# A change to a kernel

A Trainium2 kernel in raw Bass. Each change is traced through the code before it is run; then its result is given, and at the end why.

## The inputs

From the reference program:

~~~python
kernel_name = 'mk_gnn_resnorm_d4_gnn_r32_3aa79d'
~~~

The reference program's inputs, by name, type and shape:

~~~text
x: float32 [3125, 64]
src: int32 [103125]
dst: int32 [103125]
edge_type_8: int32 [103125]
L0_gnn_rel_weight: float32 [8, 4, 64, 64]
L0_gnn_attn_vec: float32 [8, 4, 64]
L0_gnn_rel_emb: float32 [8, 64]
L1_gnn_W: float32 [64, 64]
L1_gnn_b: float32 [64]
L2_gnn_weight: float32 [64, 64]
L2_gnn_bias: float32 [64]
~~~

## The kernel

This version passes the check below. Parts that the changes do not touch are left out, as marked.

~~~python
from contextlib import ExitStack
import concourse.bass as bass
from concourse import mybir
P = 128
F32 = mybir.dt.float32
F16 = mybir.dt.float16
BF16 = mybir.dt.bfloat16
I32 = mybir.dt.int32
ALU = mybir.AluOpType
ACT = mybir.ActivationFunctionType
X = mybir.AxisListType.X
N, D = 3125, 64
E = 103125
R, H = 8, 4
NT = -(-N // P)
FULL = N // P
REST = N - FULL * P
NP = NT * P
# ... lines 19 to 21 left out
WIN = 8
WINS = -(-N // WIN)
BLOCKS = EP // P
PI, PC = 108, 4
ITEMS = PI * PC
COLS = 2 * ITEMS
CELLS = NT * WIN
CI, CC = 108, 12
CITEMS = CI * CC
STEP = 3
ROUND = 4 * STEP
SPAN = ROUND + 1
S = 4
STEPS = COLS // S
BODY = 8
# ... lines 37 to 47 left out
def wait(eng, sem, value):
    eng.wait_ge(sem, value)
    eng.nop(nofuse=True)
def chain(eng, sem, start=0):
    count = [start]
    def step(ins):
        count[0] += 1
        ins.then_inc(sem, 1)
        eng.wait_ge(sem, count[0])
# ... lines 57 to 62 stand in the diff
        return self
    def __exit__(self, *a):
        return self.ctx.__exit__(*a)
    def sb(self, name, shape, dt=F32):
        return self.ctx.enter_context(self.nc.sbuf_tensor(f"{self.name}_{name}", shape, dt))
# ... lines 68 to 76 stand in the diff
    eng.wait_ge(norm_ready, k)
    v(eng.tensor_scalar(t, t, 0.1, 1e-10, ALU.mult, ALU.max))
# ... lines 79 to 119 left out
        block = s.block()
        @block.gpsimd
        def _(pool):
            pool.memset(g.ident[:], 0.0).then_inc(filled, 1)
            pool.wait_ge(filled, 1)
            pool.affine_select(out=g.ident[:], in_=g.ident[:], compare_op=ALU.not_equal, fill=1.0, base=0,
                               pattern=[[-1, P]], channel_multiplier=1).then_inc(made, 1)
            pool.iota(g.count[:], [[1, P]], base=0, channel_multiplier=0,
                      allow_small_or_imprecise_dtypes=True).then_inc(made, 1)
            pool.iota(g.count_b[:], [[1, 2 * P]], base=0, channel_multiplier=0,
                      allow_small_or_imprecise_dtypes=True).then_inc(made, 1)
        @block.vector
        def _(dve):
            dve.wait_ge(made, 3)
            dve.tensor_copy(g.ident_b[:], g.ident[:]).then_inc(filled, 1)
            dve.tensor_copy(g.ident_h[:], g.ident[:]).then_inc(filled, 1)
            dve.memset(g.one[:], 1.0).then_inc(filled, 1)
            dve.wait_ge(filled, 4)
def stage_edges(nc, g, src, dst, et):
    with Scope(nc, "stage") as s:
        pad_dst, pad_zero = s.sb("pad_dst", [1, EP - E], I32), s.sb("pad_zero", [1, EP - E], I32)
        filled, stored, x_cleared = s.sem("filled"), s.sem("stored"), s.sem("x_cleared")
        block = s.block()
        @block.vector
        def _(dve):
            dve.memset(pad_dst[:], int(PAD_DST)).then_inc(filled, 1)
            dve.memset(pad_zero[:], 0).then_inc(filled, 1)
            dve.memset(g.x[:], 0.0).then_inc(x_cleared, 1)
        @block.sync
        def _(sp):
            row = lambda a: a.rearrange("(a n) -> a n", a=1)
            for flat, given in ((g.flat_src, src), (g.flat_dst, dst), (g.flat_et, et)):
                sp.dma_start(flat[0:E].rearrange("(a n) -> a n", a=125), given.rearrange("(a n) -> a n", a=125)).then_inc(stored, 16)
            sp.wait_ge(filled, 2)
            for flat, pad in ((g.flat_src, pad_zero), (g.flat_dst, pad_dst), (g.flat_et, pad_zero)):
                sp.dma_start(row(flat[E:EP]), pad[:]).then_inc(stored, 16)
            sp.wait_ge(x_cleared, 1)
            sp.dma_start(g.x[:, 0:FULL, :], g.x_in[0:FULL * P, :].rearrange("(t p) d -> p t d", p=P)).then_inc(stored, 16)
            sp.dma_start(g.x[0:REST, FULL, :], g.x_in[FULL * P:N, :]).then_inc(stored, 16)
            sp.wait_ge(stored, 8 * 16)
def walk(nc, g, s, name, row_len, lanes, cols, tile, tiles, unit):
# ... lines 161 to 172 left out
    with Scope(nc, f"{name}_walk") as w:
        loaded, counted, compared, summed, own = (w.sem(n) for n in ("loaded", "counted", "compared", "summed", "own"))
        block = w.block()
        @block.sync
        def _(sp):
            ends = g.flat_dst.rearrange("(a b n) -> a b n", a=lr, n=row_len)
            sp.dma_start(last[:], ends[:, :, row_len - 1], allow_slow_non_contiguous=True).then_inc(loaded, 16)
        @block.gpsimd
        def _(pool):
            pool.iota(edge[:], [[tile, tiles - 1]], base=tile, channel_multiplier=0,
                      allow_small_or_imprecise_dtypes=True).then_inc(counted, 1)
            pool.iota(number[:], [[lanes, cols]], base=0, channel_multiplier=1,
                      allow_small_or_imprecise_dtypes=True).then_inc(counted, 1)
        @block.tensor
        def _(pe):
            pe.wait_ge(compared, 1)
            for c in range(lc):
                m = pe.matmul(starts[:, 0:tiles - 1], g.ones_b[0:lr, :], below[:, c, :], start=(c == 0), stop=(c == lc - 1))
            m.then_inc(summed, 1)
# ... lines 192 to 215 left out
        block = w.block()
        @block.gpsimd
        def _(pool):
            for flat, out in zip(flats, outs):
                for c in range(cols):
                    pool.indirect_dma_start(
                        out=out[:, c, :], out_offset=None, in_=flat.rearrange("(r n) -> r n", n=row_len),
                        in_offset=bass.IndirectOffsetOnAxis(ap=row_int[:, c:c + 1], axis=0)).then_inc(landed, 16)
            pool.wait_ge(landed, 16 * len(flats) * cols)
        @block.sync
        def _(sp):
            sp.dma_start(tile_dram[0:lanes * cols].rearrange("(c p) -> p c", p=lanes), tile_int[:],
                         allow_slow_non_contiguous=True).then_inc(stored, 16)
            sp.wait_ge(stored, 16)
def items_layer0(nc, g):
    with Scope(nc, "it0") as s:
# ... lines 232 to 236 left out
        turned = [s.ps(f"turned{k}", [P, PC, P]) for k in range(2)]
        with Scope(nc, "it0b") as q:
            own, ready, turn, copied, stored = (q.sem(n) for n in ("own", "ready", "turn", "copied", "stored"))
# ... lines 240 to 277 left out
            def _(sp):
                sp.wait_ge(ready, 1)
                sp.dma_start(g.key_dram[1:1 + ITEMS * PAIR].rearrange("(c p n) -> p c n", c=PC, n=PAIR), key[:]).then_inc(stored, 16)
                ends = g.key_dram[0:2 + ITEMS * PAIR].rearrange("(a n) -> a n", a=1)
                sp.dma_start(ends[:, 0:1], guard[:, 0:1]).then_inc(stored, 16)
                sp.dma_start(ends[:, 1 + ITEMS * PAIR:2 + ITEMS * PAIR], guard[:, 1:2]).then_inc(stored, 16)
                sp.wait_ge(stored, 48)
def node_table(nc, g, attn_vec, xT, factor):
    with Scope(nc, "node") as s:
        av, avT = s.sb("av", [R * H, D]), s.sb("avT", [D, R * H])
        sq = s.sb("sq", [P, NT, D])
# ... lines 289 to 291 left out
        loaded, own, turn, turned, dots, table, stored, n2_ready, norm_ready, ratio_ready, log_ready = (
            s.sem(n) for n in ("loaded", "own", "turn", "turned", "dots", "table", "stored", "n2_ready", "norm_ready",
                               "ratio_ready", "log_ready"))
        block = s.block()
# ... lines 296 to 298 left out
        def _(sp):
            sp.dma_start(av[:], attn_vec.rearrange("r h d -> (r h) d")).then_inc(loaded, 16)
            sp.wait_ge(table, 1)
            sp.dma_start(g.node_dram.rearrange("(t p) d -> p t d", p=P), g.node[:]).then_inc(stored, 16)
            sp.wait_ge(stored, 16)
        @block.tensor
        def _(pe):
            pe.wait_ge(loaded, 16)
            pe.transpose(pv[0:D, 0:R * H], av[:], g.ident[0:R * H, 0:R * H]).then_inc(turn, 1)
            for n, q in enumerate(groups):
                if n >= 2:
                    pe.wait_ge(turned, n)
                for i in range(q, min(q + 4, NT)):
                    m = pe.transpose(px[n % 2][0:D, i - q, :], g.x[:, i, :], g.ident[:])
                m.then_inc(turn, 1)
            pe.wait_ge(turned, 1 + len(groups))
# ... lines 315 to 319 left out
        def _(act):
            atanh_ratio_scalar(act, n2[:], t[:], w1[:], n2_ready, norm_ready, ratio_ready, log_ready, 1)
        @block.vector
        def _(dve):
            v = chain(dve, own)
            dve.wait_ge(turn, 1)
            dve.tensor_copy(avT[:], pv[0:D, 0:R * H]).then_inc(turned, 1)
            for n, q in enumerate(groups):
                dve.wait_ge(turn, n + 2)
                k = min(4, NT - q)
                dve.tensor_copy(xT[:, q:q + k, :], px[n % 2][0:D, 0:k, :]).then_inc(turned, 1)
            v(dve.tensor_copy(g.node[:, :, 0:D], g.x[:]))
            v(dve.tensor_tensor(sq[:], g.x[:], g.x[:], ALU.mult))
            v(dve.tensor_reduce(n2[:], sq[:], X, ALU.add))
            v(dve.tensor_copy(g.node[:, :, D:D + 1], n2[:].unsqueeze(2)))
            dve.wait_ge(dots, 1)
            for b in range(2):
                k = min(half, NT - b * half)
                v(dve.tensor_copy(g.node[:, b * half:b * half + k, D + 1:NODE],
                                  pd[:, b, 0:k * R * H].rearrange("p (t c) -> p t c", t=k)))
            dve.sem_inc(table, 1)
            atanh_ratio_vector(v, dve, n2[:], t[:], w1[:], w2[:], factor[:], n2_ready, norm_ready, ratio_ready, log_ready, 1)
def message_table(nc, g, rel_weight, xT, factor):
# ... lines 343 to 353 stand in the diff
        def _(sp):
            sp.dma_start(w[:], rel_weight.rearrange("r h i o -> i r h o")).then_inc(loaded, 16)
            for i in range(NT):
                b = i % 2
                sp.wait_ge(row_ready, i + 1)
                sp.dma_start(g.msg_dram[i * P * R:(i + 1) * P * R, :].rearrange("(p r) c -> p (r c)", r=R),
                             row[:, b].rearrange("p a c -> p (a c)")).then_inc(row_stored[b], 16)
            sp.wait_ge(row_stored[0], 16 * ((NT + 1) // 2))
            sp.wait_ge(row_stored[1], 16 * (NT // 2))
        @block.tensor
        def _(pe):
# ... lines 365 to 371 stand in the diff
                m.then_inc(product, 1)
        @block.scalar
        def _(act):
            for i in range(NT):
# ... lines 376 to 383 stand in the diff
                act.activation(th[:, b], nrm[:, b], ACT.Tanh, scale=0.1).then_inc(tanh_done, 1)
        @block.vector
# ... lines 386 to 392 stand in the diff
                v(dve.tensor_reduce(m2[:, b], sq[:, b], X, ALU.add))
# ... lines 394 to 399 stand in the diff
                v(dve.tensor_scalar(u[:, b], u[:, b], 1e-06, 0.5, ALU.add, ALU.mult))
                v(dve.reciprocal(lam[:, b], u[:, b]))
                v(dve.reciprocal(coef[:, b], nrm[:, b]))
                v(dve.tensor_tensor(coef[:, b], coef[:, b], th[:, b], ALU.mult))
                v(dve.tensor_scalar(coef[:, b], coef[:, b], f, 10.0, ALU.mult, ALU.mult))
                v(dve.tensor_tensor(coef[:, b], coef[:, b], lam[:, b], ALU.mult))
# ... lines 406 to 412 stand in the diff
    c.first_round = first_round
    c.lane, c.cell = s.sb("lane", [P, 2, STEP, P], BF16), s.sb("cell", [P, 2, STEP, CELLS], BF16)
    c.off = s.sb("off", [P, STEP, P], BF16)
    c.cell_now, c.lane_now = s.sb("cell_now", [P, 2 * ROUND]), s.sb("lane_now", [P, 2 * ROUND])
    c.part = [s.ps(f"counts{k}", [P, 2, 512]) for k in range(2)]
    c.own, c.lane_own, c.lane_ready, c.cell_ready, c.part_ready, c.copied, c.flush_ready, c.flushed = (
        s.sem(n) for n in ("counts_own", "lane_own", "lane_ready", "cell_ready", "counts_ready", "counts_copied",
                           "flush_ready", "flushed"))
    return c
def counts_tensor(pe, c, step, k):
    wait(pe, c.cell_ready, step + 1)
    wait(pe, c.lane_ready, step + 1)
    for j in range(STEP):
        m = pe.matmul(c.part[k][:, j // 2, j % 2 * CELLS:(j % 2 + 1) * CELLS], c.lane[:, k, j, :], c.cell[:, k, j, :],
                      start=True, stop=True)
    m.then_inc(c.part_ready, 1)
# ... lines 429 to 435 stand in the diff
    for j in range(STEP):
        at = k * STEP + j
        m = act.activation(c.off[:, j, :], g.count_b[:, 0:P], ACT.Square, bias=c.lane_now[:, at:at + 1])
    m.then_inc(c.lane_own, 1)
    act.wait_ge(c.lane_own, 2 * k + 2)
    act.activation(c.lane[:, k % 2], c.off[:], ACT.Relu, bias=g.one[:], scale=-1.0).then_inc(c.lane_own, 1)
    act.wait_ge(c.lane_own, 2 * k + 3)
# ... lines 443 to 448 stand in the diff
        wait(act, c.flushed, r * 32 + 16 * q + 16)
        act.copy(g.windows[:, 1 - q, CELLS:].bitcast(F32), g.zeros[:])
    act.copy(g.got[:, k % 4, 0:2 * CELLS], c.part[k % 2][:, 0, 0:2 * CELLS])
    act.copy(g.got[:, k % 4, 2 * CELLS:], c.part[k % 2][:, 1, 0:CELLS]).then_inc(c.copied, 1)
def counts_sync(sp, g, c, last):
    rounds = CITEMS // ROUND // 2
    def flush(n, q, wait_for):
        wait_for(sp, c.flush_ready, n + 1)
        base = sp.value_load(g.base[0:1, bass.ds(n + c.first_round, 1)], min_val=0, max_val=WINS - 1)
# ... lines 458 to 460 left out
    with sp.Fori(0, rounds // 2) as r:
        for q in range(2):
            flush(r * 2 + q, q, wait)
    if last:
        flush(rounds, 0, lambda eng, sem, value: eng.wait_ge(sem, value))
def window_starts(nc, g, items):
    return nc.values_load_multi_w_load_instructions(
        g.starts[0:1, items], engines=[mybir.EngineType.DVE], min_val=0, max_val=ROUND * CELLS,
        skip_runtime_bounds_check_because="from one item to the next the window goes up by at most one")[1]
def counts_vector(nc, dve, g, c, r, k, meanwhile=lambda j: None):
    step, q, two, four = r * BODY + k, k // 4, k % 2, k % 4
    if k == 0:
        c.n = 1
        dve.tensor_copy(c.cell_now[:], g.cell_col[:, bass.ds((r * 2 + c.first_round) * ROUND, 2 * ROUND)]).then_inc(c.own, 1)
    if four == 0:
        c.at = window_starts(nc, g, bass.ds((r * 2 + q + c.first_round) * ROUND, ROUND))
    wait(dve, c.copied, step + 3)
    if four == 0:
        c.n += 1
        dve.tensor_copy(g.windows[:, q, 0:CELLS], g.windows[:, 1 - q, bass.ds(c.at[0], CELLS)]).then_inc(c.own, 1)
    for j in range(STEP):
        i = four * STEP + j
        dve.wait_ge(c.own, c.n)
        to = g.windows[:, q, bass.ds(c.at[i], CELLS)] if i else g.windows[:, q, 0:CELLS]
        c.n += 1
        dve.tensor_tensor(to, to, g.got[:, four, j * CELLS:(j + 1) * CELLS], ALU.add).then_inc(c.own, 1)
        at = k * STEP + j
# ... lines 488 to 498 left out
def counts_vector_last(nc, dve, g, c):
    dve.wait_ge(c.copied, STEPS + 4)
    at = window_starts(nc, g, slice(CITEMS, CITEMS + ROUND))
    dve.tensor_copy(g.windows[:, 0, 0:CELLS], g.windows[:, 1, bass.ds(at[0], CELLS)]).then_inc(c.own, 1)
    for i in range(ROUND):
        dve.wait_ge(c.own, i + 1)
        to = g.windows[:, 0, bass.ds(at[i], CELLS)] if i else g.windows[:, 0, 0:CELLS]
        j = i % STEP
# ... lines 507 to 532 stand in the diff
            step = r * BODY + k
            for free in slot_free:
                wait(pool, free, step + 1)
            if k % 4 == 0:
                pool.tensor_copy(idx[:, k // 4], cols[:, bass.ds(step * S, 4 * S)]).then_inc(idx_ready, 1)
                wait(pool, idx_ready, r * 2 + k // 4 + 1)
            for j in range(S):
                at = k % 4 * S + j
                pool.indirect_dma_start(
                    out=out[:, k % 4, j, :], out_offset=None, in_=table[:, :],
                    in_offset=bass.IndirectOffsetOnAxis(ap=idx[:, k // 4, at:at + 1], axis=0)).then_inc(landed[k % 4], 16)
def edge_products(nc, g, a):
    with Scope(nc, "prod") as s:
# ... lines 546 to 548 left out
        ohT = s.sb("ohT", [P, 2, S, P])
# ... lines 550 to 552 left out
        turned = [s.ps(f"turned{k}", [P, S, P], BF16) for k in range(2)]
        xd = [s.ps(f"xd{k}", [P, S, P]) for k in range(2)]
        landed = [s.sem(f"landed{k}") for k in range(4)]
        idx_ready, slot_free, oh_ready, turn, ohT_ready, xd_ready, sq_taken, own, primed = (
            s.sem(n) for n in ("idx_ready", "slot_free", "oh_ready", "turn", "ohT_ready", "xd_ready", "sq_taken", "own",
                               "primed"))
        tiles = s.sb("tiles", [1, ITEMS + 2], I32)
        c = counts_scope(g, s, 0)
        block = s.block()
        OWN = 8
        @block.sync
        def _(sp):
            sp.dma_start(tiles[:, 0:ITEMS], g.tile0_dram[0:ITEMS].rearrange("(a n) -> a n", a=1)).then_inc(primed, 16)
            sp.wait_ge(primed, 17)
            counts_sync(sp, g, c, False)
        @block.gpsimd
        def _(pool):
            gathers(pool, xs, g.node_dram, g.src_col, idx, idx_ready, (slot_free, sq_taken), landed)
# ... lines 571 to 604 stand in the diff
                    counts_scalar(act, g, c, r, k)
        @block.vector
        def _(dve):
            def one_hot(slot, cols):
                dve.tensor_tensor(oh[:, slot], g.count[:].unsqueeze(1).to_broadcast([P, S, P]),
# ... lines 610 to 623 stand in the diff
                    wait(dve, landed[four], r * 128 + (k // 4) * 64 + 64)
                    dve.wait_ge(own, base + 1)
                    picked = rel[:, two].unsqueeze(3).to_broadcast([P, S, R, H])
                    dve.tensor_tensor(ws[:, two].rearrange("p j (r h) -> p j r h", r=R),
                                      xs[:, four, :, D + 1:NODE].rearrange("p j (r h) -> p j r h", r=R), picked,
                                      ALU.mult).then_inc(own, 1)
                    wait(dve, xd_ready, step + 1)
                    dve.tensor_tensor(prod[:, two], xd[two][:, :, 0:D], xs[:, four, :, 0:D], ALU.mult).then_inc(own, 1)
                    dve.tensor_tensor(wd[:, two].rearrange("p j (r h) -> p j r h", r=R),
# ... lines 633 to 638 left out
                    dve.tensor_reduce(a.gram[:, cols], prod[:, two], X, ALU.add).then_inc(own, 1)
# ... lines 640 to 642 left out
                    dve.tensor_copy(a.d2[:, cols], xd[two][:, :, D]).then_inc(own, 1)
# ... lines 644 to 647 left out
def edge_weights(nc, g, a):
    with Scope(nc, "wts") as s:
        w0, w1, w2, w3 = (s.sb(n, [P, COLS]) for n in ("w0", "w1", "w2", "w3"))
        own, n2_ready, norm_ready, ratio_ready, log_ready = (
            s.sem(n) for n in ("own", "n2_ready", "norm_ready", "ratio_ready", "log_ready"))
        block = s.block()
        G, s2, d2 = a.gram[:], a.s2[:], a.d2[:]
        @block.scalar
        def _(act):
            atanh_ratio_scalar(act, G, w0[:], w1[:], n2_ready, norm_ready, ratio_ready, log_ready, 1)
# ... lines 658 to 685 left out
    with Scope(nc, "scan") as s:
# ... lines 687 to 693 left out
        turned = [s.ps(f"turned{k}", [P, 4, P]) for k in range(2)]
        pe_ends = s.ps("ends_turned", [P, 512])
        loaded, turn, taken, own, ends_ready, endsT, carry_ready, carried, ex_ready, back, backed = (
            s.sem(n) for n in ("loaded", "turn", "taken", "own", "ends_ready", "endsT", "carry_ready", "carried",
                               "ex_ready", "back", "backed"))
        block = s.block()
        @block.sync
        def _(sp):
            for d, k in enumerate((kp, kc, kn)):
                sp.dma_start(k[:], g.key_dram[d:d + PI * SEQ].rearrange("(q n) -> q n", n=SEQ)).then_inc(loaded, 16)
# ... lines 704 to 734 left out
        def _(act):
            act.wait_ge(carry_ready, 3)
            act.activation(sc[:], sc[:], ACT.Exp).then_inc(ex_ready, 1)
        @block.vector
        def _(dve):
# ... lines 740 to 753 left out
            for d, (brk, src, out) in enumerate(((kp, sc, fwd), (kn, fwd, bwd))):
                flip = (lambda t: t) if d == 0 else (lambda t: t[:, ::-1])
# ... lines 756 to 774 left out
            for h in range(H):
                for q in range(0, 8, 4):
                    dve.wait_ge(back, n + 1)
                    out = g.ex[:].rearrange("p (q m) h -> p m q h", m=8)[:, q:q + 4, :, h]
                    dve.tensor_copy(out, turned[n % 2][:, :, 0:PI]).then_inc(backed, 1)
                    n += 1
            dve.wait_ge(backed, n)
def edge_sums(nc, g):
    with Scope(nc, "sums") as s:
# ... lines 784 to 789 left out
        tiles = s.sb("tiles", [1, ITEMS + 4], I32)
        landed = [s.sem(f"landed{k}") for k in range(SLOTS)]
        idx_ready, val_ready, part_ready, primed, own, cleared = (
            s.sem(n) for n in ("idx_ready", "val_ready", "part_ready", "primed", "own", "cleared"))
        c = counts_scope(g, s, CITEMS // ROUND // 2)
        block = s.block()
        @block.sync
        def _(sp):
            sp.wait_ge(cleared, 1)
            sp.dma_start(tiles[:, 4:], g.tile0_dram[0:ITEMS].rearrange("(a n) -> a n", a=1)).then_inc(primed, 16)
            sp.wait_ge(primed, 16)
            counts_sync(sp, g, c, True)
        @block.scalar
        def _(act):
# ... lines 804 to 809 stand in the diff
            gathers(pool, msg, g.msg_dram, g.msg_col, idx, idx_ready, (val_ready,), landed)
        @block.tensor
        def _(pe):
            with pe.Fori(0, STEPS // 2) as r:
                for k in range(2):
                    wait(pe, val_ready, r * 2 + k + SLOTS + 1)
                    for j in range(2):
                        for h in range(2):
                            m = pe.matmul(part[k][:, j, 0:OUTC], oh[:, k, 2 * j + h, :], val[:, k, 2 * j + h, :],
                                          start=(h == 0), stop=(h == 1))
                    m.then_inc(part_ready, 1)
                    counts_tensor(pe, c, r * 2 + k, k)
        @block.vector
        def _(dve):
            def tiles_of(items):
                return nc.values_load_multi_w_load_instructions(
                    tiles[0:1, items], engines=[mybir.EngineType.DVE], min_val=0, max_val=NT - 1,
                    skip_runtime_bounds_check_because="an item's tile is a count of NT - 1 comparisons")[1]
# ... lines 828 to 832 left out
            dve.memset(tiles[:, 0:4], 0).then_inc(cleared, 1)
# ... lines 834 to 837 left out
            m.then_inc(cleared, 1)
            dve.wait_ge(cleared, 2)
# ... lines 840 to 842 left out
            with dve.Fori(0, STEPS // BODY) as r:
                for k in range(BODY):
                    step = r * BODY + k
                    cols = bass.ds(step * S, S)
                    h = k % 2
                    if k % 4 == 0:
                        at = tiles_of(bass.ds((r * BODY + k) * 2, 8))
# ... lines 850 to 862 left out
            at = tiles_of(slice(ITEMS, ITEMS + 4))
# ... lines 864 to 867 left out
def finish_layer0(nc, g):
    with Scope(nc, "fin0") as s:
        TH = NT * H
        sq = s.sb("sq", [P, NT, D])
        sq4 = s.sb("sq4", [P, NT, D])
        h_new = s.sb("h_new", [P, NT, D])
        inv, den, coef, n2, t, w1, w2, f = (s.sb(n, [P, NT, H]) for n in ("inv", "den", "coef", "n2", "t", "w1", "w2", "f"))
        a2, nrm, th = (s.sb(n, [P, NT]) for n in ("a2", "nrm", "th"))
        st = s.sb("st", [P, 2, NT])
        own, n2_ready, norm_ready, ratio_ready, log_ready, a2_ready, root, tanh_done, var_ready, root_ready, shrink_ready = (
            s.sem(n) for n in ("own", "n2_ready", "norm_ready", "ratio_ready", "log_ready", "a2_ready", "root",
                               "tanh_done", "var_ready", "root_ready", "shrink_ready"))
        block = s.block()
        heads = g.sums[:, :, 0:MSG].rearrange("p t (h c) -> p t h c", h=H)
        @block.scalar
        def _(act):
            atanh_ratio_scalar(act, n2[:], t[:], w1[:], n2_ready, norm_ready, ratio_ready, log_ready, 1)
            act.wait_ge(n2_ready, 2)
            act.activation(w1[:], n2[:], ACT.Sqrt).then_inc(shrink_ready, 1)
            act.wait_ge(a2_ready, 1)
            act.activation(nrm[:], a2[:], ACT.Sqrt).then_inc(root, 1)
            act.wait_ge(root, 1)
            act.activation(th[:], nrm[:], ACT.Tanh, scale=0.1).then_inc(tanh_done, 1)
            layer_norm_scalar(act, st, var_ready, root_ready, 1)
# ... lines 892 to 927 left out
def items_matrix(nc, g):
    with Scope(nc, "cmi") as q:
# ... lines 930 to 934 left out
        turned = [q.ps(f"turned{k}", [P, 4, P]) for k in range(2)]
        own, ready, turn, copied, cleared, loaded = (q.sem(n) for n in ("own", "ready", "turn", "copied", "cleared", "loaded"))
        block = q.block()
# ... lines 938 to 941 left out
        def _(sp):
            sp.wait_ge(cleared, 1)
            sp.dma_start(windows[:, ROUND:], g.tile1_dram[0:CITEMS].rearrange("(a n) -> a n", a=1)).then_inc(loaded, 16)
            sp.wait_ge(loaded, 16)
        @block.vector
        def _(dve):
# ... lines 948 to 964 left out
            dve.sem_inc(ready, 1)
            n = 0
            for col in (g.minus_lane_col, g.cell_col):
                for c in range(0, CC, 4):
                    n += 1
                    dve.wait_ge(turn, n)
                    dve.tensor_copy(col[:, c * CI:(c + 4) * CI].rearrange("p (c i) -> p c i", c=4),
                                    turned[(n - 1) % 2][:, :, 0:CI]).then_inc(copied, 1)
            dve.wait_ge(loaded, 16)
# ... lines 974 to 976 left out
            at, off = (a[:].rearrange("a (n i) -> a n i", i=ROUND) for a in (windows, offset))
# ... lines 978 to 981 left out
        def _(pe):
            pe.wait_ge(ready, 1)
            n = 0
            for arr in jobs:
                for c in range(0, CC, 4):
                    if n >= 2:
                        pe.wait_ge(copied, n - 1)
                    for j in range(4):
# ... lines 990 to 1014 stand in the diff
            v(dve.reciprocal(g.per_deg[:], m[:]))
            dve.wait_ge(root, 1)
            v(dve.reciprocal(m[:], r[:]))
            v(dve.scalar_tensor_tensor(g.root_deg[:], deg[:], 0.0, m[:], ALU.is_gt, ALU.mult))
# ... lines 1019 to 1024 stand in the diff
        feat = s.sb("feat", [P, NT, D])
# ... lines 1026 to 1048 stand in the diff
                sp.dma_start(w[:], w_dram[:, :]).then_inc(loaded, 16)
                sp.dma_start(bias[:], b_dram.rearrange("(a n) -> a n", a=1).to_broadcast([P, D])).then_inc(loaded, 16)
                sp.wait_ge(loaded, 32)
            if out is not None:
                sp.wait_ge(stored, 1)
                sp.dma_start(out[0:FULL * P, :].rearrange("(t p) d -> p t d", p=P), g.x[:, 0:FULL, :]).then_inc(loaded, 16)
                sp.dma_start(out[FULL * P:N, :], g.x[0:REST, FULL, :]).then_inc(loaded, 16)
                sp.wait_ge(loaded, 32)
# ... lines 1057 to 1069 stand in the diff
            pe.wait_ge(ready, 1)
            for n, q in enumerate(groups):
                k = min(4, NT - q)
# ... lines 1073 to 1076 left out
                m.then_inc(turn, 1)
                pe.wait_ge(turned, n + 1)
                for i in range(k):
                    m = pe.matmul(pw[:, i, :], xT[:, i, :], w[:], start=True, stop=True)
                m.then_inc(turn, 1)
        def times_w_vector(dve, out):
            for n, q in enumerate(groups):
                k = min(4, NT - q)
                dve.wait_ge(turn, 2 * n + 1)
                dve.tensor_copy(xT[:, 0:k, :], px[0:D, 0:k, :]).then_inc(turned, 1)
                dve.wait_ge(turn, 2 * n + 2)
# ... lines 1088 to 1090 left out
        def _(pe):
# ... lines 1092 to 1095 left out
            if not reverse:
                for j in range(NT):
                    if j >= 2:
                        pe.wait_ge(taken, j - 1)
                    for i in range(NT):
                        m = pe.matmul(pc[j % 2][:, 0:3 * D], g.matrix[:, j * P:(j + 1) * P, i],
# ... lines 1102 to 1124 stand in the diff
            if has_w and not pre:
                times_w_tensor(pe, agg)
        @block.vector
        def _(dve):
            v = chain(dve, own)
            if pre:
                dve.sem_inc(ready, 1)
# ... lines 1132 to 1135 left out
            for b in range(3):
                v(dve.tensor_copy(parts[:, :, b, :], feat[:]))
                if b < 2:
# ... lines 1139 to 1144 stand in the diff
            v(dve.tensor_tensor(agg[:], agg[:], bc(scale_out), ALU.mult))
            if has_w and not pre:
                dve.sem_inc(ready, 1)
                times_w_vector(dve, agg)
            if has_w:
                v(dve.tensor_tensor(agg[:], agg[:], bias[:].unsqueeze(1).to_broadcast([P, NT, D]), ALU.add))
# ... lines 1151 to 1158 left out
def build(nc, x, src, dst, edge_type_8, rel_weight, attn_vec, rel_emb, W1, b1, W2, b2, out):
# ... lines 1160 to 1166 left out
    g.matrix_dram = dram("matrix", [P, WINS - 1 + ROUND, CELLS], F16)
    g.tile0_dram, g.tile1_dram = dram("tiles0", [ITEMS], I32), dram("tiles1", [CITEMS], I32)
    with Scope(nc, "g") as s:
        g.ident, g.ident_b, g.ident_h = s.sb("ident", [P, P]), s.sb("ident_b", [P, P], BF16), s.sb("ident_h", [P, P], F16)
        g.count, g.one, g.ones_b = s.sb("count", [P, P]), s.sb("one", [P, 1]), s.sb("ones_b", [P, P], BF16)
# ... lines 1172 to 1177 left out
        items = Scope(nc, "items")
        g.minus_lane_col, g.cell_col = items.sb("minus_lane_col", [P, CITEMS]), items.sb("cell_col", [P, CITEMS])
        g.starts, g.base = items.sb("starts", [1, CITEMS + ROUND], I32), items.sb("base", [1, CITEMS // ROUND + 1], I32)
        g.windows, g.got = items.sb("windows", [P, 2, SPAN * CELLS], F16), items.sb("got", [P, 4, STEP * CELLS], F16)
        g.zeros = items.sb("zeros", [P, ROUND * CELLS // 2])
# ... lines 1183 to 1189 stand in the diff
                g.node = n0.sb("node", [P, NT, NODE])
                with Scope(nc, "l0t") as t0:
                    xT, factor = t0.sb("xT", [D, NT, P]), t0.sb("factor", [P, NT])
                    node_table(nc, g, attn_vec, xT, factor)
                    message_table(nc, g, rel_weight, xT, factor)
                with Scope(nc, "l0a") as a0:
                    a = Shared()
                    a.s2, a.d2, a.gram = (a0.sb(n, [P, COLS]) for n in ("s2", "d2", "gram"))
                    a.ps, a.pd = a0.sb("ps", [P, COLS, H]), a0.sb("pd", [P, COLS, H])
                    edge_products(nc, g, a)
                    edge_weights(nc, g, a)
            g.sums = l0.sb("sums", [P, NT, OUTC])
# ... lines 1202 to 1212 stand in the diff
            graph_layer(nc, g, "mean3", False, False, g.per_deg[:, deg_out], g.per_deg[:, deg_in], None, None, False, out)
_INS = ["x", "src", "dst", "edge_type_8", "L0_gnn_rel_weight", "L0_gnn_attn_vec", "L0_gnn_rel_emb", "L1_gnn_W",
        "L1_gnn_b", "L2_gnn_weight", "L2_gnn_bias"]
def kernel(**inputs):
# ... lines 1217 to 1222 left out
    for name in _INS:
        a = _np.ascontiguousarray(inputs[name])
        arrays[f"in_{name}"] = a
        args.append(nc.dram_tensor(f"in_{name}", a.shape, _mybir.dt.from_np(a.dtype), kind="ExternalInput").ap())
    args.append(nc.dram_tensor("out_0", (N, D), F32, kind="ExternalOutput").ap())
# ... lines 1228 to 1230 left out
~~~

## The check

Each version is built for the chip and then run in the instruction-level simulator with its race detector on. The run must end, and the outputs must be finite and agree with the reference within bounds. A version can fail by a data race, a semaphore race, a deadlock, NaN or inf, wrong values, a read of memory that it has not written, or a refusal by the build. The simulator fills memory that was never written with NaN and refuses most reads of bytes that still belong to an earlier tile. The race detector takes semaphore waits and drains, with what follows from them, as order. Queue order serves between TensorE's matmuls and transposes, except in the row-tile case below; on another engine it does not order a compute instruction's write after an earlier compute instruction's read, whatever the distance. It also counts as data races, when nothing orders them, two engines on one PSUM bank and 32-partition quadrant, reads included; two matmuls from different row tiles of one tiling mode into one bank and quadrant; and two Pool instructions in which different Q7 cores both read or both write the same 16 partitions, the cores being counted from each operand's start partition. A wait on an engine's compute instruction covers its earlier compute instructions. Most reads of SBUF or PSUM bytes last written under another tensor's name are refused, padding included.

## Change 1, to the kernel above

~~~diff
--- before.py
+++ after.py
@@ -57,6 +57,7 @@
         return ins
     return step
 class Scope:
+    used = []
     def __init__(self, nc, name):
         self.nc, self.name, self.ctx = nc, name, ExitStack()
     def __enter__(self):
@@ -68,9 +69,15 @@
     def ps(self, name, shape, dt=F32):
         return self.ctx.enter_context(self.nc.psum_tensor(f"{self.name}_{name}", shape, dt))
     def sem(self, name):
-        return self.ctx.enter_context(self.nc.semaphore(f"{self.name}_{name}"))
+        handle = self.nc.alloc_semaphore(name=f"{self.name}_{name}")
+        self.ctx.callback(Scope.used.append, handle)
+        return handle
     def block(self):
         return self.ctx.enter_context(self.nc.Block())
+def clear_used_semaphores(nc):
+    nc.clear_and_free_semaphores(list(Scope.used))
+    Scope.used.clear()
+    nc.all_engine_barrier()
 def atanh_ratio_vector(v, eng, n2, t, w1, w2, out, n2_ready, norm_ready, ratio_ready, log_ready, k):
     v(eng.tensor_scalar(n2, n2, 1e-20, None, ALU.max))
     eng.sem_inc(n2_ready, 1)
@@ -343,11 +350,11 @@
     with Scope(nc, "msg") as s:
         w = s.sb("w", [D, R, H, D])
         m2, nrm, th, u, lam, coef = (s.sb(n, [P, 2, R * H]) for n in ("m2", "nrm", "th", "u", "lam", "coef"))
-        sq = s.sb("sq", [P, 2, R * H, D])
+        sq, m = s.sb("sq", [P, 2, R * H, D]), s.sb("m", [P, 2, R * H, D])
         row = s.sb("row", [P, 2, R * H, HEAD])
         pm = [s.ps(f"pm{k}", [P, R * H, D]) for k in range(2)]
-        loaded, own, product, squared, m2_ready, root, tanh_done, row_ready = (
-            s.sem(n) for n in ("loaded", "own", "product", "squared", "m2_ready", "root", "tanh_done", "row_ready"))
+        loaded, own, product, squared, moved, m2_ready, root, tanh_done, row_ready = (
+            s.sem(n) for n in ("loaded", "own", "product", "squared", "moved", "m2_ready", "root", "tanh_done", "row_ready"))
         row_stored = [s.sem(f"row_stored{b}") for b in range(2)]
         block = s.block()
         @block.sync
@@ -365,7 +372,7 @@
             pe.wait_ge(loaded, 16)
             for i in range(NT):
                 if i >= 2:
-                    pe.wait_ge(row_ready, i - 1)
+                    pe.wait_ge(moved, i - 1)
                 for q in range(R // 2):
                     m = pe.matmul(pm[i % 2][:, q * 2 * H:(q + 1) * 2 * H, :].rearrange("p a d -> p (a d)"), xT[:, i, :],
                                   w[:, 2 * q:2 * q + 2].rearrange("i r h o -> i (r h o)"), start=True, stop=True)
@@ -376,8 +383,11 @@
                 b = i % 2
                 act.wait_ge(product, i + 1)
                 if i >= 2:
+                    act.wait_ge(m2_ready, i - 1)
+                act.activation(sq[:, b], pm[b][:], ACT.Square).then_inc(squared, 1)
+                if i >= 2:
                     act.wait_ge(row_ready, i - 1)
-                act.activation(sq[:, b], pm[b][:], ACT.Square).then_inc(squared, 1)
+                act.copy(m[:, b], pm[b][:]).then_inc(moved, 1)
                 act.wait_ge(m2_ready, i + 1)
                 act.activation(nrm[:, b], m2[:, b], ACT.Sqrt).then_inc(root, 1)
                 act.wait_ge(root, i + 1)
@@ -386,7 +396,7 @@
         def _(dve):
             v = chain(dve, own)
             v(dve.memset(row[:, :, :, D + 1:HEAD], 1.0))
-            for i in range(NT):
+            def norms(i):
                 b = i % 2
                 f = factor[:, i:i + 1]
                 dve.wait_ge(squared, i + 1)
@@ -394,6 +404,12 @@
                 v(dve.tensor_scalar(m2[:, b], m2[:, b], f, f, ALU.mult, ALU.mult))
                 v(dve.tensor_scalar(m2[:, b], m2[:, b], 1e-20, None, ALU.max))
                 dve.sem_inc(m2_ready, 1)
+            norms(0)
+            for i in range(NT):
+                b = i % 2
+                f = factor[:, i:i + 1]
+                if i + 1 < NT:
+                    norms(i + 1)
                 dve.wait_ge(tanh_done, i + 1)
                 v(dve.tensor_tensor(u[:, b], th[:, b], th[:, b], ALU.mult))
                 v(dve.tensor_scalar(u[:, b], u[:, b], -1.0, 1.0, ALU.mult, ALU.add))
@@ -406,7 +422,7 @@
                 if i >= 2:
                     dve.wait_ge(row_stored[b], 16 * (i // 2))
                 v(dve.tensor_copy(row[:, b, :, D:D + 1], lam[:, b].unsqueeze(2)))
-                v(dve.tensor_tensor(row[:, b, :, 0:D], pm[b][:], coef[:, b].unsqueeze(2).to_broadcast([P, R * H, D]), ALU.mult))
+                v(dve.tensor_tensor(row[:, b, :, 0:D], m[:, b], coef[:, b].unsqueeze(2).to_broadcast([P, R * H, D]), ALU.mult))
                 dve.sem_inc(row_ready, 1)
 def counts_scope(g, s, first_round):
     c = Shared()
@@ -429,7 +445,7 @@
 def counts_scalar_prime(act, c):
     act.sem_inc(c.copied, 4)
     act.sem_inc(c.flushed, 16)
-def counts_scalar(act, g, c, r, k):
+def lanes_scalar(act, g, c, r, k):
     if k == 0:
         act.copy(c.lane_now[:], g.minus_lane_col[:, bass.ds((r * 2 + c.first_round) * ROUND, 2 * ROUND)]).then_inc(c.lane_own, 1)
         act.wait_ge(c.lane_own, 1)
@@ -443,6 +459,7 @@
     act.sem_inc(c.lane_ready, 1)
     if k == BODY - 1:
         act.sem_clear(c.lane_own)
+def counts_scalar(act, g, c, r, k):
     wait(act, c.part_ready, r * BODY + k + 1)
     if k % 4 == 2:
         q = k // 4
@@ -507,26 +524,6 @@
         dve.tensor_tensor(to, to, g.got[:, i // STEP, j * CELLS:(j + 1) * CELLS], ALU.add).then_inc(c.own, 1)
     dve.wait_ge(c.own, ROUND + 1)
     dve.sem_inc(c.flush_ready, 1)
-def load_matrix(nc, g):
-    with Scope(nc, "load") as s:
-        loaded, cleared = s.sem("loaded"), s.sem("cleared")
-        block = s.block()
-        cuts = [WINS * k // 8 for k in range(9)]
-        def load(eng, which):
-            for k in which:
-                eng.dma_start(g.matrix[:, cuts[k] * WIN:cuts[k + 1] * WIN].rearrange("p n t -> p (n t)"),
-                              g.matrix_dram[:, cuts[k]:cuts[k + 1], :].rearrange("p w c -> p (w c)")).then_inc(loaded, 16)
-            eng.wait_ge(loaded, 16 * 8)
-        @block.vector
-        def _(dve):
-            dve.memset(g.matrix[:, WINS * WIN:], 0.0).then_inc(cleared, 1)
-            dve.wait_ge(cleared, 1)
-        @block.sync
-        def _(sp):
-            load(sp, range(0, 4))
-        @block.scalar
-        def _(act):
-            load(act, range(4, 8))
 def gathers(pool, out, table, cols, idx, idx_ready, slot_free, landed):
     with pool.Fori(0, STEPS // BODY) as r:
         for k in range(BODY):
@@ -571,34 +568,47 @@
         @block.tensor
         def _(pe):
             pe.wait_ge(primed, 17)
-            def targets(step, slot, wait_for):
-                wait_for(pe, oh_ready, step + 1)
+            def turn_one_hots(slot):
                 for j in range(S):
                     m = pe.transpose(turned[slot][:, j, :], oh[:, slot, j, :], g.ident_b[:])
                 m.then_inc(turn, 1)
-                wait_for(pe, ohT_ready, step + 1)
+            def targets(slot, at):
                 for j in range(2):
-                    tile = pe.value_load(tiles[0:1, bass.ds(step * 2 + j, 1)], min_val=0, max_val=NT - 1)
                     for h in range(2):
                         m = pe.matmul(xd[slot][:, 2 * j + h, 0:NODE], ohT[:, slot, 2 * j + h, :],
-                                      g.node[:, bass.ds(tile, 1), :].rearrange("p a d -> p (a d)"), start=True, stop=True)
+                                      g.node[:, bass.ds(at[j], 1), :].rearrange("p a d -> p (a d)"), start=True, stop=True)
                 m.then_inc(xd_ready, 1)
-            targets(0, 0, lambda eng, sem, value: eng.wait_ge(sem, value))
+            def tiles_of(items):
+                return nc.values_load_multi_w_load_instructions(
+                    tiles[0:1, items], engines=[mybir.EngineType.PE], min_val=0, max_val=NT - 1,
+                    skip_runtime_bounds_check_because="an item's tile is a count of NT - 1 comparisons")[1]
+            for k in range(2):
+                pe.wait_ge(oh_ready, k + 1)
+                turn_one_hots(k)
+            pe.wait_ge(ohT_ready, 1)
+            targets(0, tiles_of(slice(0, 2)))
             with pe.Fori(0, STEPS // 2) as r:
+                at = tiles_of(bass.ds(r * 4 + 2, 4))
                 for k in range(2):
-                    targets(r * 2 + k + 1, 1 - k, wait)
-                    counts_tensor(pe, c, r * 2 + k, k)
+                    step = r * 2 + k
+                    wait(pe, oh_ready, step + 3)
+                    turn_one_hots(k)
+                    wait(pe, ohT_ready, step + 2)
+                    targets(1 - k, at[2 * k:2 * k + 2])
+                    counts_tensor(pe, c, step, k)
         @block.scalar
         def _(act):
             counts_scalar_prime(act, c)
             act.sem_inc(sq_taken, 4)
-            act.wait_ge(turn, 1)
-            act.copy(ohT[:, 0], turned[0][:]).then_inc(ohT_ready, 1)
+            for k in range(2):
+                act.wait_ge(turn, k + 1)
+                act.copy(ohT[:, k], turned[k][:]).then_inc(ohT_ready, 1)
             with act.Fori(0, STEPS // BODY) as r:
                 for k in range(BODY):
                     step = r * BODY + k
-                    two = (k + 1) % 2
-                    wait(act, turn, step + 2)
+                    two = k % 2
+                    lanes_scalar(act, g, c, r, k)
+                    wait(act, turn, step + 3)
                     act.copy(ohT[:, two], turned[two][:]).then_inc(ohT_ready, 1)
                     wait(act, landed[k % 4], r * 128 + (k // 4) * 64 + 64)
                     act.copy(a.s2[:, bass.ds(step * S, S)], xs[:, k % 4, :, D]).then_inc(sq_taken, 1)
@@ -610,14 +620,16 @@
                                   g.lane_col[:, cols].unsqueeze(2).to_broadcast([P, S, P]), ALU.is_equal).then_inc(oh_ready, 1)
             dve.memset(tiles[:, ITEMS:], 0).then_inc(primed, 1)
             dve.sem_inc(slot_free, 4)
-            one_hot(0, slice(0, S))
+            for k in range(2):
+                one_hot(k, slice(k * S, (k + 1) * S))
+            dve.wait_ge(turn, 1)
             with dve.Fori(0, STEPS // BODY) as r:
                 for k in range(BODY):
                     step = r * BODY + k
                     two, four = k % 2, k % 4
                     base = k * OWN
                     cols = bass.ds(step * S, S)
-                    one_hot(1 - two, bass.ds(step * S + S, S))
+                    one_hot(two, bass.ds(step * S + 2 * S, S))
                     dve.tensor_tensor(rel[:, two], g.count[:, 0:R].unsqueeze(1).to_broadcast([P, S, R]),
                                       g.et_col[:, cols].unsqueeze(2).to_broadcast([P, S, R]), ALU.is_equal).then_inc(own, 1)
                     counts_vector(nc, dve, g, c, r, k)
@@ -804,6 +816,7 @@
             counts_scalar_prime(act, c)
             with act.Fori(0, STEPS // BODY) as r:
                 for k in range(BODY):
+                    lanes_scalar(act, g, c, r, k)
                     counts_scalar(act, g, c, r, k)
         @block.gpsimd
         def _(pool):
@@ -990,25 +1003,47 @@
                         m = pe.transpose(turned[n % 2][:, j, 0:CI], arr[:, c + j, :], g.ident[0:CI, 0:CI])
                     m.then_inc(turn, 1)
                     n += 1
-def out_degrees(nc, g):
-    with Scope(nc, "deg") as s:
+def load_matrix(nc, g):
+    with Scope(nc, "load") as s:
+        CHUNKS = 10
+        BY_VECTOR = 13
+        cuts = [WINS * k // CHUNKS * WIN for k in range(CHUNKS + 1)]
+        sums = s.sb("sums", [P, CHUNKS, NT])
         deg, m, r = s.sb("deg", [P, 2, NT]), s.sb("m", [P, 2, NT]), s.sb("r", [P, 2, NT])
-        own, ready, root, summed = s.sem("own"), s.sem("ready"), s.sem("root"), s.sem("summed")
-        junk = s.sb("junk", [P, NP], F16)
+        junk = s.sb("junk", [P, cuts[-1] - cuts[-2] + WIN], F16)
+        loaded = [s.sem(f"loaded{k}") for k in range(CHUNKS)]
+        own, summed, cleared, ready, root = (s.sem(n) for n in ("own", "summed", "cleared", "ready", "root"))
         block = s.block()
-        BY_VECTOR = 13
+        @block.sync
+        def _(sp):
+            for k in range(CHUNKS):
+                sp.dma_start(g.matrix[:, cuts[k]:cuts[k + 1]].rearrange("p n t -> p (n t)"),
+                             g.matrix_dram[:, cuts[k] // WIN:cuts[k + 1] // WIN, :].rearrange("p w c -> p (w c)")).then_inc(loaded[k], 16)
+            for k in range(CHUNKS):
+                sp.wait_ge(loaded[k], 16)
         @block.scalar
         def _(act):
-            for i in range(BY_VECTOR, NT):
-                act.activation(junk[:], g.matrix[:, :, i], ACT.Copy, accum_out=deg[:, 0, i:i + 1]).then_inc(summed, 1)
-                act.wait_ge(summed, i + 1 - BY_VECTOR)
+            n = 0
+            for k in range(CHUNKS):
+                act.wait_ge(loaded[k], 16)
+                for i in range(BY_VECTOR, NT):
+                    act.activation(junk[:, 0:cuts[k + 1] - cuts[k]], g.matrix[:, cuts[k]:cuts[k + 1], i], ACT.Copy,
+                                   accum_out=sums[:, k, i:i + 1]).then_inc(summed, 1)
+                    n += 1
+                    act.wait_ge(summed, n)
             act.wait_ge(ready, 1)
             act.activation(r[:], m[:], ACT.Sqrt).then_inc(root, 1)
         @block.vector
         def _(dve):
             v = chain(dve, own)
-            v(dve.tensor_reduce(deg[:, 0, 0:BY_VECTOR], g.matrix[:, :, 0:BY_VECTOR].rearrange("p n t -> p t n"), X, ALU.add))
-            dve.wait_ge(summed, NT - BY_VECTOR)
+            dve.memset(g.matrix[:, WINS * WIN:], 0.0).then_inc(cleared, 1)
+            dve.wait_ge(cleared, 1)
+            for k in range(CHUNKS):
+                dve.wait_ge(loaded[k], 16)
+                v(dve.tensor_reduce(sums[:, k, 0:BY_VECTOR], g.matrix[:, cuts[k]:cuts[k + 1], 0:BY_VECTOR].rearrange("p n t -> p t n"),
+                                    X, ALU.add))
+            dve.wait_ge(summed, CHUNKS * (NT - BY_VECTOR))
+            v(dve.tensor_reduce(deg[:, 0, :], sums[:].rearrange("p k t -> p t k"), X, ALU.add))
             v(dve.tensor_copy(deg[:, 1, :], g.deg_in[:]))
             v(dve.tensor_scalar(m[:], deg[:], 1.0, None, ALU.max))
             dve.sem_inc(ready, 1)
@@ -1019,6 +1054,7 @@
 def graph_layer(nc, g, name, pre, reverse, scale_in, scale_out, w_dram, b_dram, relu, out=None):
     with Scope(nc, name) as s:
         has_w = w_dram is not None
+        TURN = 5
         w = s.sb("w", [D, D])
         bias = s.sb("bias", [P, D])
         xT = s.sb("xT", [D, 4, P])
@@ -1026,23 +1062,24 @@
         parts = s.sb("parts", [P, NT, 3, D], BF16)
         agg = feat
         st = g.st
-        flip = s.sb("flip", [P, 2, 8, P], F16)
+        flip = s.sb("flip", [P, 3, TURN, P], F16)
         px = s.ps("px", [P, 4, P])
         pw = s.ps("pw", [P, 4, D])
         pc = [s.ps(f"pc{k}", [P, 512]) for k in range(2)]
-        pt = [s.ps(f"pt{k}", [P, 8, P], F16) for k in range(2)]
+        pt = [s.ps(f"pt{k}", [P, 8, P], F16) for k in range(3)]
         loaded, own, parts_ready, summed, taken, var_ready, root_ready = (
             s.sem(n) for n in ("loaded", "own", "parts_ready", "summed", "taken", "var_ready", "root_ready"))
         if has_w:
             ready, turn, turned, multiplied = (s.sem(n) for n in ("ready", "turn", "turned", "multiplied"))
         if reverse:
-            flipped, flip_turn = s.sem("flipped"), s.sem("flip_turn")
+            flipped, flip_turn = [s.sem(f"flipped{k}") for k in range(2)], s.sem("flip_turn")
         if out is not None:
             stored = s.sem("stored")
         block = s.block()
         bc = lambda a: a.unsqueeze(2).to_broadcast([P, NT, D])
         groups = list(range(0, NT, 4))
-        jgroups = list(range(0, NT, 8))
+        jgroups = list(range(0, NT, TURN))
+        steps = [(i, q) for i in range(NT) for q in jgroups]
         @block.sync
         def _(sp):
             if has_w:
@@ -1057,13 +1094,10 @@
         @block.scalar
         def _(act):
             if reverse:
-                n = 0
-                for i in range(NT):
-                    for q in jgroups:
-                        k = min(8, NT - q)
-                        act.wait_ge(flip_turn, n + 1)
-                        act.copy(flip[:, n % 2, 0:k, :], pt[n % 2][:, 0:k, :]).then_inc(flipped, 1)
-                        n += 1
+                for n in range(0, len(steps), 2):
+                    k = min(TURN, NT - steps[n][1])
+                    act.wait_ge(flip_turn, n + 1)
+                    act.copy(flip[:, n % 3, 0:k, :], pt[n % 3][:, 0:k, :]).then_inc(flipped[0], 1)
             layer_norm_scalar(act, st, var_ready, root_ready, 1)
         def times_w_tensor(pe, src):
             pe.wait_ge(loaded, 32)
@@ -1102,23 +1136,23 @@
                                       parts[:, i].rearrange("p a d -> p (a d)"), start=(i == 0), stop=(i == NT - 1))
                     m.then_inc(summed, 1)
             else:
-                steps = [(i, q) for i in range(NT) for q in jgroups]
                 def turn_group(n):
                     i, q = steps[n]
-                    if n >= 2:
-                        pe.wait_ge(flipped, n - 1)
-                    for j in range(q, min(q + 8, NT)):
-                        m = pe.transpose(pt[n % 2][:, j - q, :], g.matrix[:, j * P:(j + 1) * P, i], g.ident_h[:])
+                    if n >= 3:
+                        pe.wait_ge(flipped[(n - 3) % 2], (n - 3) // 2 + 1)
+                    for j in range(q, min(q + TURN, NT)):
+                        m = pe.transpose(pt[n % 3][:, j - q, :], g.matrix[:, j * P:(j + 1) * P, i], g.ident_h[:])
                     m.then_inc(flip_turn, 1)
                 turn_group(0)
+                turn_group(1)
                 for n, (i, q) in enumerate(steps):
-                    if n + 1 < len(steps):
-                        turn_group(n + 1)
-                    pe.wait_ge(flipped, n + 1)
+                    if n + 2 < len(steps):
+                        turn_group(n + 2)
+                    pe.wait_ge(flipped[n % 2], n // 2 + 1)
                     if q == 0 and i >= 2:
                         pe.wait_ge(taken, i - 1)
-                    for j in range(q, min(q + 8, NT)):
-                        m = pe.matmul(pc[i % 2][:, 0:3 * D], flip[:, n % 2, j - q, :],
+                    for j in range(q, min(q + TURN, NT)):
+                        m = pe.matmul(pc[i % 2][:, 0:3 * D], flip[:, n % 3, j - q, :],
                                       parts[:, j].rearrange("p a d -> p (a d)"), start=(j == 0), stop=(j == NT - 1))
                     if q == jgroups[-1]:
                         m.then_inc(summed, 1)
@@ -1139,6 +1173,12 @@
                     v(dve.tensor_tensor(feat[:], feat[:], parts[:, :, b, :], ALU.subtract))
             dve.sem_inc(parts_ready, 1)
             for j in range(NT):
+                if reverse:
+                    for n, (i, q) in enumerate(steps):
+                        if i == j and n % 2:
+                            k = min(TURN, NT - q)
+                            dve.wait_ge(flip_turn, n + 1)
+                            dve.tensor_copy(flip[:, n % 3, 0:k, :], pt[n % 3][:, 0:k, :]).then_inc(flipped[1], 1)
                 dve.wait_ge(summed, j + 1)
                 dve.tensor_reduce(agg[:, j, :], pc[j % 2][:, 0:3 * D].rearrange("p (b d) -> p d b", b=3), X, ALU.add).then_inc(taken, 1)
             dve.wait_ge(taken, NT)
@@ -1183,7 +1223,7 @@
         items_matrix(nc, g)
         with Scope(nc, "l0") as l0:
             g.src_col, g.msg_col = (l0.sb(n, [P, COLS], I32) for n in ("src_col", "msg_col"))
-            g.lane_col, g.et_col = l0.sb("lane_col", [P, COLS + 4]), l0.sb("et_col", [P, COLS])
+            g.lane_col, g.et_col = l0.sb("lane_col", [P, COLS + 2 * S]), l0.sb("et_col", [P, COLS])
             items_layer0(nc, g)
             g.ex = l0.sb("ex", [P, COLS, H])
             with Scope(nc, "l0n") as n0:
@@ -1202,11 +1242,11 @@
             edge_sums(nc, g)
             finish_layer0(nc, g)
         items.__exit__(None, None, None)
+        clear_used_semaphores(nc)
         with Scope(nc, "m") as m:
             g.st = m.sb("st", [P, 2, NT])
             g.matrix = m.sb("matrix", [P, NP, NT], F16)
             load_matrix(nc, g)
-            out_degrees(nc, g)
             deg_out, deg_in = 0, 1
             graph_layer(nc, g, "conv1", True, False, g.root_deg[:, deg_out], g.root_deg[:, deg_in], W1, b1, False)
             graph_layer(nc, g, "conv2", False, True, g.root_deg[:, deg_out], g.root_deg[:, deg_out], W2, b2, True)
~~~

### Trace

1. Hunks in order.
 - `Scope.sem` allocates with `alloc_semaphore`; exit only appends to `Scope.used`; `clear_used_semaphores` is new.
 - `message_table`: new `m` tile, new `moved` semaphore, `norms(i)` hoisted one tile ahead.
 - `counts_scalar` is split into `lanes_scalar` and the rest.
 - The old `load_matrix` and `out_degrees` merge into a new `load_matrix`: 10 chunks, `loaded[k]`, `sums`, smaller `junk`.
 - `edge_products`: one-hots and transposes run two steps ahead; tile numbers load four at a time; `lane_col` becomes COLS + 8.
 - `edge_sums`: calls `lanes_scalar` then `counts_scalar`.
 - `graph_layer`: TURN 5, three `pt`/`flip` slots, even copies on scalar, odd on vector, two `flipped` semaphores.
 - `build`: the clear goes before scope "m"; `out_degrees` is removed.

2. Semaphores. Does holding them exhaust the semaphores a kernel can take? Visible scopes before the clear: setup 2, stage 3, it0b 5, node 11, msg 11, prod 4+9+8 = 21, wts 5, scan 11, sums SLOTS+6+8 (about 18), fin0 11, cmi 6. Two walks at roughly 7 each bring it near 118. After the clear: load 15, conv1 11, conv2 14, mean3 8. It fits. Each scope gets fresh handles, so values start at zero. The clear follows a Block exit and is followed by `all_engine_barrier`. The handles of scope "m" stay in `Scope.used` at the end; only a second build in one process would meet them, and nothing printed does that.

3. `message_table`, deadlock question. Scalar i=0: square, copy to `m[0]`, wait m2_ready 1, sqrt, tanh. Vector: `norms(0)`, then `norms(1)` waits squared 2. Scalar reaches the square of i=1 after tanh 0, which needs only m2_ready 1. At i=2 the square waits m2_ready 1, then the copy waits row_ready 1. Vector meanwhile does row 0 right after `norms(1)`; at loop 1 it waits squared 3, given before the row_ready wait. At i=24, squared 25 likewise precedes the row_ready 23 wait. No cycle.

4. Same function, races. `m[b]` is read by the row product after tanh_done i+1; the copy precedes that tanh on scalar, so it is covered. `m[b]`, `nrm[b]` and `th[b]` are rewritten after row_ready i-1, which counts row i-2. `sq[b]` is rewritten after m2_ready i-1, past its reduce. `m2[b]` in `norms(i)` is rewritten after vector waited tanh_done i-1 in trip i-2. PE rewrites `pm[b]` after moved i-1, which also covers the square. `m` adds 16 KiB; the tiles live here sum roughly to 150 KiB.

5. `lanes_scalar`. Can it overwrite `c.lane[k%2]` before PE reads it? At step s scalar has already run `counts_scalar(s-1)`, which waited part_ready s, beyond the matmuls of s-2. `c.part` reuse: PE at s waits lane_ready s+1, sent after scalar's `got` copies of s-1. Both call sites keep that order.

6. `edge_products`, `oh`. Vector step s writes `oh[s%2]` for step s+2; the old content is read by turn s+1. Step 0: `dve.wait_ge(turn, 1)`. Step 1: xd_ready 1 was waited, and the first `targets` follows both prologue turns. Step s: xd_ready s comes from PE trip s-2, after turn s+1. At 215 the same holds. Closed.

7. `turned` and `ohT`. PE trip s rewrites `turned[s%2]`; it needs ohT_ready s+1, waited in trip s-1 as (s-1)+2, and for s=0 in the prologue. Scalar step s rewrites `ohT[s%2]` after turn s+3; PE's `targets` for step s were issued in trip s-1, before that turn. `xd[(s+1)%2]` was read by vector in step s-1; oh_ready s+3 is raised at the start of vector step s, which covers it.

8. Liveness here. PE trip s needs oh_ready s+3 (vector step s start), ohT_ready s+2 (scalar step s-1), lane_ready s+1 (scalar step s, first action) and cell_ready s+1 (vector step s). Vector's copied s+3 with prime 4 needs scalar through s-2; its xd_ready s+1 comes from PE trip s-1. Nothing circles.

9. Bounds. `tiles_of(bass.ds(r * 4 + 2, 4))` at r=107 gives 430 to 433, within ITEMS + 2 = 434, and 432 and 433 are set to zero by the memset counted in primed 17. One-hot at step 215 reads columns 868 to 871, inside 872. Who writes `lane_col[:, 864:872]`? The lines are left out, in `items_layer0`, which the diff does not alter. A fill to an open end would cover the growth; a fill of exactly four would leave columns 868 to 871 unwritten. This stays open.

10. New `load_matrix`. WINS=391, cuts/8 = 0,39,...,351,391. The last chunk is 320 columns, `junk` has 328. Columns 3128 to 3199 are zeroed and add nothing to the sum. Each chunk has its own semaphore. Scalar waits after every activation, so `junk` rewrites are ordered; vector waits summed 120, then reduces `sums`, each half of which is fully written. Reduces go into fp32. The matrix is 160000 bytes, and the other tiles there shrink.

11. `graph_layer` reverse. PSUM: px 1, pw 1, pc 2, pt 3 = 7 banks. Steps 125. `turn_group(3)` waits flipped[0] ≥ 1, copy 0; `turn_group(4)` waits flipped[1] ≥ 1, copy 1; `turn_group(124)` waits flipped[1] ≥ 61, copy 121. Matmul 124 waits flipped[0] ≥ 63, matching 63 even steps. Copy n into `flip[n%3]` waits flip_turn n+1; that group is issued after the matmuls of n-3. Copy n-3 sits on the other engine, but PE waited for it before turning n.

12. Can vector's reduce block its own copies? For j, summed j+1 needs matmul 5j+4. Before that PE issues groups 5j+5 and 5j+6, which wait for copies 5j+2 and 5j+3, both done earlier in j. `taken` i-1 is given in vector's trip i-2. No cycle. The loop names `i`, `q`, `k` do not overwrite `j`.

13. Weighing. Every printed handshake closes. The riskiest new access is the cross-engine `flip[n%3]` rewrite, closed by `dve.wait_ge(flip_turn, n + 1)` and the matching scalar wait. The remaining doubts are the unprinted `lane_col` tail and the builder's handling of semaphores. A pass is forecast.

Verdict before the run: it passes the check (chance of passing: 76 in 100).

### Result

The version passed the check.

## Why change 1 passed

A near version failed with a semaphore race:

~~~text
SemaphoreRace: SP (I-89) increments semaphore 101:stage_stored from 0 to 16 but is not ordered after Pool (I-80), which cleared it: on hardware the increment may land before that and be discarded.
~~~

From that version to this one:

~~~diff
--- before.py
+++ after.py
@@ -58,12 +58,11 @@
     return step
 class Scope:
+    used = []
     def __init__(self, nc, name):
-        self.nc, self.name, self.ctx, self.sems = nc, name, ExitStack(), []
+        self.nc, self.name, self.ctx = nc, name, ExitStack()
     def __enter__(self):
         return self
     def __exit__(self, *a):
-        self.ctx.__exit__(*a)
-        if self.sems:
-            self.nc.clear_and_free_semaphores(self.sems)
+        return self.ctx.__exit__(*a)
     def sb(self, name, shape, dt=F32):
         return self.ctx.enter_context(self.nc.sbuf_tensor(f"{self.name}_{name}", shape, dt))
@@ -71,8 +70,13 @@
         return self.ctx.enter_context(self.nc.psum_tensor(f"{self.name}_{name}", shape, dt))
     def sem(self, name):
-        self.sems.append(self.nc.alloc_semaphore(name=f"{self.name}_{name}"))
-        return self.sems[-1]
+        handle = self.nc.alloc_semaphore(name=f"{self.name}_{name}")
+        self.ctx.callback(Scope.used.append, handle)
+        return handle
     def block(self):
         return self.ctx.enter_context(self.nc.Block())
+def clear_used_semaphores(nc):
+    nc.clear_and_free_semaphores(list(Scope.used))
+    Scope.used.clear()
+    nc.all_engine_barrier()
 def atanh_ratio_vector(v, eng, n2, t, w1, w2, out, n2_ready, norm_ready, ratio_ready, log_ready, k):
     v(eng.tensor_scalar(n2, n2, 1e-20, None, ALU.max))
@@ -1239,4 +1243,5 @@
             finish_layer0(nc, g)
         items.__exit__(None, None, None)
+        clear_used_semaphores(nc)
         with Scope(nc, "m") as m:
             g.st = m.sb("st", [P, 2, NT])
~~~

The easiest break is a semaphore number that is cleared, freed and taken again. The near version's `__exit__` called `self.nc.clear_and_free_semaphores(self.sems)` for each scope, with no barrier after it. The message shows the outcome: SP's increment of `101:stage_stored` was not ordered after Pool's clear. `stage_edges` lets SP issue its first DMAs with no prior wait. Number 101 had probably belonged to the preceding setup scope, though the message does not name the earlier owner. The rule comes from the message: an increment must be ordered after the clear, or on hardware it may be discarded.

Here `self.ctx.callback(Scope.used.append, handle)` only records a handle at scope exit, so no number is reused before the clear. `clear_used_semaphores` runs once, after `finish_layer0` has closed its block. It ends with `nc.all_engine_barrier()`, so every increment in scope "m" follows the clear. Holding the handles costs about 118 semaphores; the Trainium skill's overview gives 256 on the core, of which some are reserved.

The other handshakes close as well. For `flip[:, n % 3]`, the copy of group n waits for `flip_turn` n+1. PE issues that transpose after the matmuls of n-3 and after waiting for copy n-3 through `flipped[(n - 3) % 2]`.

The trace in hindsight. The forecast was right. Step 2 decided it: it named the clear, the Block exit before it and `all_engine_barrier` after it, and its semaphore total recounts to about 118. It did not ask which engine clears, nor which increment could overtake the clear. It said "Each scope gets fresh handles", which holds up to the clear; afterwards the clear and barrier carry the case.



Step 9 left the `lane_col[:, 864:872]` tail open on left-out lines, and the pass settles that it causes no failure in the check. Step 2's walk counts and SLOTS, and step 4's space total, were estimates; the build's acceptance settles both limits.

To carry over. When a change clears and frees semaphores for reuse, check that an all-engine barrier or a wait orders every engine's next increment after the clear, including a DMA queue that starts without waiting. If handles are held back instead, count them against the 256 on the core, of which some are reserved.
